# A change to a kernel

A Trainium2 kernel in raw Bass for eight cores. Each change is traced through the code before it is run; then its result is given, and at the end why.

## The inputs

From the reference program:

~~~python
kernel_name = 'mk_xattn_ffn_d1_seqx_r4_f18d63'
~~~

The reference program's inputs, by name, type and shape, before any split over the cores:

~~~text
x: float32 [32, 112, 256]
ctx_1024: float32 [32, 375, 256]
L0_xattn_ln_l_w: float32 [256]
L0_xattn_ln_l_b: float32 [256]
L0_xattn_ln_c_w: float32 [256]
L0_xattn_ln_c_b: float32 [256]
L0_xattn_Wq: float32 [256, 1024]
L0_xattn_Wkv: float32 [256, 2048]
L0_xattn_Wo: float32 [1024, 256]
L0_xattn_bo: float32 [256]
L0_ffn_w1_w: float32 [1024, 256]
L0_ffn_w1_s: float32 [1024]
L0_ffn_w2_w: float32 [1024, 256]
L0_ffn_w2_s: float32 [1024]
L0_ffn_h1_w: float32 [1024, 1024]
L0_ffn_h1_s: float32 [1024]
L0_ffn_h2_w: float32 [1024, 1024]
L0_ffn_h2_s: float32 [1024]
L0_ffn_w3_w: float32 [256, 1024]
L0_ffn_w3_s: float32 [256]
~~~

## The kernel

This version passes the check below. Parts that the changes do not touch are left out, as marked.

~~~python
from contextlib import ExitStack
import numpy as np
import concourse.bass as bass
from concourse import mybir
ALU = mybir.AluOpType
ACT = mybir.ActivationFunctionType
F32 = mybir.dt.float32
F32R = mybir.dt.float32r
I32 = mybir.dt.int32
U16 = mybir.dt.uint16
CORES = 8
B, NQ, DIM = 32, 112, 256
E = B // CORES
SK, H, D = 375, 16, 64
INNER = H * D
HID = 1024
P = 128
KC = DIM // P
SC, SP_ = 3, SK // 3
SKE = SK + 1
PAIRS = H // 2
QUADS = H // 4
# ... lines 23 to 26 left out
CLIP = 11.0
MAGIC = 1597463007.0
NEWTON = 3
ROWS = E * NQ
EARLY_ROWS = (E - 1) * NQ
HC = HID // P
# ... lines 33 to 36 left out
LOOK = 1024
# ... lines 38 to 44 left out
def units_of_iteration(e):
# ... lines 46 to 48 left out
    for j in range(QUADS):
        units += [("K", e + 1, 2 * j), ("K", e + 1, 2 * j + 1)]
        if j:
            units.append(("O", e, j - 1))
        if j == 1:
            units += [("V", e + 1) + hc for hc in V_LOW]
        if e == E - 2 and 2 <= j < E:
            units.append(("T", j - 2))
    units += [("V", e + 1, 1, 0), ("V", e + 1, 1, 1)]
    if e == E - 2:
        units.append(("Z", 0))
    units += [("O", e, 3), ("V", e + 1, 1, 2)]
    if e < E - 2:
        units += [("X", e + 2, k) for k in range(KC)]
    return units + [("W", e)]
PROLOGUE = ([("X", 0, k) for k in range(KC)] + [("K", 0, m) for m in range(PAIRS)]
            + [("V", 0) + hc for hc in V_LOW + V_HIGH[:1]] + [("L", k) for k in range(KC)]
            + [("V", 0) + hc for hc in V_HIGH[1:]] + [("Q", m) for m in range(PAIRS)] + [("X", 1, k) for k in range(KC)])
FF_UNITS = ([(g, m) for m in range(HC) for g in "GH"] + [("M", m) for m in range(HC - 1)] + [("Z", 1)]
            + [("M", HC - 1)] + [("N", m) for m in range(HC)] + [("F", r) for r in range(E)])
ORDER = PROLOGUE + [u for e in range(E) for u in units_of_iteration(e)] + FF_UNITS
PLACE = {u: n for n, u in enumerate(ORDER)}
assert len(PLACE) == len(ORDER)
# ... lines 72 to 85 stand in the diff
    eps, minus_half, one_half_more = const[0], const[1], const[2]
    pool_ops = nc.gpsimd
    pool_ops.tensor_tensor(v, var, eps, ALU.add).then_inc(newton, 1)
    pool.wait_ge(newton, first + 1)
    pool_ops.tensor_tensor(h, v, minus_half, ALU.mult).then_inc(newton, 1)
    pool_ops.tensor_scalar(out.bitcast(I32), v.bitcast(I32), -0.5, MAGIC, ALU.mult, ALU.add).then_inc(newton, 1)
    for k in range(NEWTON):
# ... lines 93 to 100 left out
        last = k == NEWTON - 1
        pool_ops.tensor_tensor(out, out, t, ALU.mult).then_inc(done if last else newton, 1)
NEWTON_OPS = 3 + 4 * NEWTON - 1
def inverse_root_on_vector(nc, dve, out, var, work, newton, first, done):
# ... lines 105 to 109 left out
    for k in range(NEWTON):
# ... lines 111 to 116 left out
        last = k == NEWTON - 1
        nc.vector.scalar_tensor_tensor(out=out, in0=t, scalar=1.5, in1=out, op0=ALU.add, op1=ALU.mult
                                       ).then_inc(done if last else newton, 1)
VECTOR_OPS = 3 + 3 * NEWTON - 1
def inverse_root_of_column(nc, dve, out, var, work, newton, first, done):
# ... lines 122 to 126 left out
    for k in range(NEWTON):
# ... lines 128 to 131 left out
        last = k == NEWTON - 1
        nc.vector.scalar_tensor_tensor(out=out, in0=t, scalar=1.5, in1=out, op0=ALU.add, op1=ALU.mult
                                       ).then_inc(done if last else newton, 1)
COLUMN_OPS = 3 + 2 * NEWTON - 1
def program(nc, io, out):
    ff_copy = nc.dram_tensor("ff_copy", [P, FF_COLS], F32, kind="Internal").ap()
    with ExitStack() as ctx:
# ... lines 139 to 141 left out
        place = {"next": base}
        def size(shape):
            return 4 * int(np.prod(shape[1:]))
        def sb(name, shape, dt=F32):
            at = place["next"]
            place["next"] = at + (size(shape) + 31) // 32 * 32
            assert place["next"] <= base + 53000 * 4, (name, place["next"] - base)
            return nc.alloc_sbuf_tensor_at(name, shape, dt, offset=at)
        def over(start, *tensors):
            at, made = start, []
            for name, shape, dt in tensors:
                made.append(nc.alloc_sbuf_tensor_at(name, shape, dt, offset=at))
                at += (size(shape) + 31) // 32 * 32
            return made, at
        def sem(name):
            return ctx.enter_context(nc.semaphore(name))
        wkv_at = place["next"]
        wkv_hi = sb("wkv_hi", [P, KC, 2 * INNER], F32R)
        wkv_lo = sb("wkv_lo", [P, KC, 2 * INNER], F32R)
        wo_hi = sb("wo_hi", [P, PAIRS, DIM], F32R)
        wo_lo = sb("wo_lo", [P, PAIRS, DIM], F32R)
        ctx_at = place["next"]
        ctx_in = sb("ctx_in", [SP_, SC, DIM])
        ctx_n = sb("ctx_n", [SP_, SC, DIM])
        ctx_f = sb("ctx_f", [P, KC, SK])
        ctx_end = place["next"]
# ... lines 168 to 177 stand in the diff
        v_at = place["next"]
        v = sb("v", [SP_, SC, H, D1])
        probs_at = place["next"]
        probs = sb("probs", [SP_, 2, SC, 4 * NQ])
        o = sb("o", [NQ, 2, 4 * D])
        oT_hi = sb("oT_hi", [P, PAIRS, NQ], F32R)
        oT_lo = sb("oT_lo", [P, PAIRS, NQ], F32R)
        v_end = place["next"]
# ... lines 186 to 191 left out
        ff_scales = s1, s2, t1, t2 = [sb(name, [P, HC]) for name in FF_SCALES]
        stats = sb("stats", [P, SC, 6])
        mv = sb("mv", [P, SC, 2])
        rstd = sb("rstd", [P, SC, 1])
# ... lines 196 to 231 left out
        def early_part(name, chunks):
            first = W_FIRST[name]
            return early[:, first:first + W_COLS[name]].rearrange("p (k n) -> p k n", k=chunks)
        w1, w2, h1 = early_part("w1", KC), early_part("w2", KC), early_part("h1", HC)
        banks = ctx.enter_context(nc.psum_tensor("banks", [P, 8, 512], F32))
        scores, mixed = banks[:, SCORES:MIXED, :], banks[:, MIXED:, :]
        kv_in = [sem("kv_in%d" % n) for n in range(KV_PARTS)]
        wo_in, wq_in, bo_in, s3_in = sem("wo_in"), sem("wq_in"), sem("bo_in"), sem("s3_in")
        lnc_in, lnl_in = sem("lnc_in"), sem("lnl_in")
        scales_in, scaled = sem("scales_in"), sem("scaled")
        heads = [sem("head%d" % n) for n in range(KV_PARTS)]
        tails = [sem("tail%d" % n) for n in range(KV_PARTS)]
        wq_head, wq_cut = sem("wq_head"), sem("wq_cut")
        wo_head, wo_cut = sem("wo_head"), sem("wo_cut")
        set_up, ident_set, zeros_set = sem("set_up"), sem("ident_set"), sem("zeros_set")
        ctx0_loaded = [sem("ctx0_loaded%d" % c) for c in range(SC)]
        ctx_loaded, x_loaded = sem("ctx_loaded"), sem("x_loaded")
        stats_done, mv_ready, rstd_ready, ctx_normed = sem("stats_done"), sem("mv_ready"), sem("rstd_ready"), sem("ctx_normed")
        x_stats_done, x_mv_ready, x_rstd_ready = sem("x_stats_done"), sem("x_mv_ready"), sem("x_rstd_ready")
        x_normed1, x_normed2, x_biased = sem("x_normed1"), sem("x_normed2"), sem("x_biased")
        newton, column_newton, vector_newton = sem("newton"), sem("column_newton"), sem("vector_newton")
# ... lines 253 to 259 stand in the diff
            "x1_ready", "x1_stats", "x1_mv", "x1_rstd", "x1_normed"))
        ff_copied, early_in, h2_in, w3_in = sem("ff_copied"), sem("early_in"), sem("h2_in"), sem("w3_in")
        looked, low_ready, inexact_set = sem("looked"), sem("low_ready"), sem("inexact_set")
        gated_heads, hidden_heads, hidden_ready = sem("gated_heads"), sem("hidden_heads"), sem("hidden_ready")
        scaled_rows, summed, stored = sem("scaled_rows"), sem("summed"), sem("stored")
        emptied = {"A": act_emptied, "D": dve_emptied, "Y": x1_ready}
        def wait_ready(eng, unit):
            eng.wait_ge(unit_ready, PLACE[unit] + 1)
        def wait_emptied(eng, unit, engine):
            eng.wait_ge(emptied[engine], count(engine, unit))
        def bank(unit):
# ... lines 271 to 277 stand in the diff
                return mixed[:, 0, :]
            return banks[:, FF_BANKS[FF_UNITS.index(unit) % 8], :]
        GATED, MIDDLE, LAST = 0, HC, 2 * HC
        with nc.Block() as block:
            @block.sync
            def _(sp):
                def load_ctx(e):
                    sp.wait_ge(ctx_normed, e * SC)
                    sp.dma_start(ctx_in[:], io["ctx"][e]).then_inc(ctx_loaded, 16)
                def load_kv(n):
                    w = slice(n * KV_COLS, (n + 1) * KV_COLS)
                    sp.dma_start(raw_kv[:, :, w], io["wkv"][:, :, w]).then_inc(kv_in[n], 16)
                def copy_ff(first, end):
                    sp.dma_start(ff_copy[:, first:end], io["ff"][:, first:end]).then_inc(ff_copied, 16)
                for c in range(SC):
                    sp.dma_start(ctx_in[:, c, :], io["ctx"][0, :, c, :]).then_inc(ctx0_loaded[c], 16)
                load_kv(0)
                for t, name in ((lnc_w, "lnc_w"), (lnc_b, "lnc_b")):
                    sp.dma_start(t[:], io[name]).then_inc(lnc_in, 16)
                sp.dma_start(x[:], io["x"].rearrange("e n d -> n e d")).then_inc(x_loaded, 16)
# ... lines 298 to 300 left out
                sp.dma_start(raw_q[:], io["wq"]).then_inc(wq_in, 16)
                load_ctx(1)
                sp.dma_start(raw_o[:], io["wo"]).then_inc(wo_in, 16)
                sp.dma_start(bo_rows[:], io["bo"].partition_broadcast(P)).then_inc(bo_in, 16)
                sp.dma_start(s3_rows[:], io["s3"].partition_broadcast(P)).then_inc(s3_in, 16)
                for t, name in zip(ff_scales, FF_SCALES):
                    sp.dma_start(t[:], io[name]).then_inc(scales_in, 16)
# ... lines 308 to 310 left out
                for n in range(KV_PARTS):
                    sp.wait_ge(tails[n], 1)
                sp.wait_ge(wo_cut, 1)
                wait_ready(sp, ("Q", PAIRS - 1))
                sp.wait_ge(ff_copied, 32)
                sp.dma_start(early[:], ff_copy[:, 0:EARLY]).then_inc(early_in, 16)
                load_ctx(3)
                sp.wait_ge(early_in, 16)
                copy_ff(EARLY, FF_COLS)
                sp.wait_ge(ff_copied, 48)
# ... lines 321 to 327 stand in the diff
                roots_done = {"n": 0}
                def roots(out, mean_var, n, ready, at_least, done):
                    pool.wait_ge(ready, at_least)
                    inverse_root(nc, pool, out[:], mean_var[:, :, 1:2], [const[:, 0:n, k:k + 1] for k in range(3)],
                                 [work[:, 0:n, k:k + 1] for k in range(3)], newton, NEWTON_OPS * roots_done["n"], done)
# ... lines 333 to 352 stand in the diff
                    nc.gpsimd.tensor_tensor(wkv_lo[:, :, w], raw_kv[:, :, w], wkv_hi[:, :, w], ALU.subtract
                                            ).then_inc(tails[n], 1)
                nc.gpsimd.memset(ident[:], 0.0).then_inc(ident_set, 1)
                pool.wait_ge(ident_set, 1)
                nc.gpsimd.affine_select(out=ident[:], in_=ident[:], compare_op=ALU.not_equal, fill=1.0,
                                        base=0, pattern=[[-1, P]], channel_multiplier=1).then_inc(ident_set, 1)
                for k, c in enumerate((EPS, -0.5, 1.5)):
                    nc.gpsimd.memset(const[:, :, k:k + 1], c).then_inc(set_up, 1)
# ... lines 361 to 370 stand in the diff
                tail(2)
                roots(x_rstd2, x_mv2, E, x_mv_ready, 2 * E, x_rstd_ready)
                pool.wait_ge(wq_head, 1)
# ... lines 374 to 393 stand in the diff
                    for _ in range(n):
                        nc.tensor.matmul(mixed[:, 1, 0:P], ident[:], ident[:], start=True, stop=True)
                def open_unit(unit):
                    before = None
# ... lines 398 to 405 stand in the diff
                        wait_emptied(pe, before, readers(before)[-1])
                    return bank(unit)
                def in_three(out, terms, start=True, stop=True):
                    passes = [(a, b) for sh, sl, mh, ml in terms for a, b in ((sh, mh), (sh, ml), (sl, mh))]
                    for n, (a, b) in enumerate(passes):
                        last = nc.tensor.matmul(out, a, b, start=start and n == 0, stop=stop and n == len(passes) - 1)
                    return last
                def transpose_ctx(e):
                    for k in range(KC):
                        ps = open_unit(("X", e, k))
                        if k == 0:
                            pe.wait_ge(ctx_normed, SC * (e + 1))
                        for c in range(SC):
                            last = nc.tensor.transpose(ps[:, c * SP_:(c + 1) * SP_], ctx_n[:, c, k * P:(k + 1) * P],
                                                       ident[0:SP_, 0:SP_])
                        last.then_inc(unit_ready, 1)
                def transpose_latents():
                    for k in range(KC):
                        ps = open_unit(("L", k))
                        pe.wait_ge(x_normed2, E)
                        for e in range(E):
                            last = nc.tensor.transpose(ps[:, e * NQ:(e + 1) * NQ], x_n2[:, e, k * P:(k + 1) * P],
                                                       ident[0:NQ, 0:NQ])
                        last.then_inc(unit_ready, 1)
                def project_k(e, pairs):
                    spaces = [open_unit(("K", e, m)) for m in pairs]
                    for k in range(KC):
                        if 0 in pairs:
                            wait_emptied(pe, ("X", e, k), "D")
                        for m, ps in zip(pairs, spaces):
                            w = slice(m * P, (m + 1) * P)
                            last = in_three(ps[:, 0:SKE], [(wkv_hi[:, k, w], wkv_lo[:, k, w], ctxT_hi[:, k, :], ctxT_lo[:, k, :])],
                                            start=k == 0, stop=k == KC - 1)
                            if k == KC - 1:
                                last.then_inc(unit_ready, 1)
                def project_v(e, half, c):
                    w = slice(INNER + half * 512, INNER + (half + 1) * 512)
                    ps = open_unit(("V", e, half, c))
                    s = slice(c * SP_, (c + 1) * SP_)
                    in_three(ps[0:SP_, :], [(ctxT_hi[:, k, s], ctxT_lo[:, k, s], wkv_hi[:, k, w], wkv_lo[:, k, w])
                                            for k in range(KC)]).then_inc(unit_ready, 1)
                def project_q(m):
                    ps = open_unit(("Q", m))
                    w = slice(m * P, (m + 1) * P)
                    for k in range(KC):
                        if m == 0:
                            pe.wait_ge(x_split, k + 1)
                        last = in_three(ps[:, 0:ROWS], [(wq_hi[:, k, w], wq_lo[:, k, w], xT_hi[:, k, :], xT_lo[:, k, :])],
# ... lines 454 to 473 stand in the diff
                            wait_emptied(pe, ("V", e) + hc, readers(("V", e) + hc))
                    if j >= 2:
                        wait_emptied(pe, ("O", e, j - 2), "D")
                    elif e:
                        if j == 1:
# ... lines 479 to 485 stand in the diff
                        for c in range(SC):
                            last = nc.tensor.matmul(mixed[0:NQ, j % 2, h * D1:(h + 1) * D1],
                                                    probs[:, j % 2, c, h * NQ:(h + 1) * NQ], v[:, c, 4 * j + h, :],
                                                    start=c == 0, stop=c == SC - 1)
                    last.then_inc(mixed_ready, 1)
                def transpose_o(e, j):
                    ps = bank(("O", e, j))
                    pe.wait_ge(o_normed, QUADS * e + j + 1)
                    for n in range(2):
                        last = nc.tensor.transpose(ps[:, n * NQ:(n + 1) * NQ], o[:, j % 2, n * P:(n + 1) * P],
                                                   ident[0:NQ, 0:NQ])
                    last.then_inc(unit_ready, 1)
                def project_o(e, pairs):
                    ps = bank(("W", e))
                    wait_emptied(pe, ("O", e, max(QUADS - 2, pairs[-1] // 2)), "D")
                    last = in_three(ps[0:NQ, 0:DIM], [(oT_hi[:, m, :], oT_lo[:, m, :], wo_hi[:, m, :], wo_lo[:, m, :])
                                                      for m in pairs], start=0 in pairs, stop=PAIRS - 1 in pairs)
                    if PAIRS - 1 in pairs:
                        last.then_inc(unit_ready, 1)
                def transpose_rows(e):
                    ps = open_unit(("T", e))
                    pe.wait_ge(x1_normed, e + 1)
                    for k in range(KC):
                        last = nc.tensor.transpose(ps[:, k * NQ:(k + 1) * NQ], x1_n[:, e, k * P:(k + 1) * P],
                                                   ident[0:NQ, 0:NQ])
                    last.then_inc(unit_ready, 1)
                def sum_low_bits(i):
                    ps = open_unit(("Z", i)) if i == 0 else open_ff(("Z", i))
                    pe.wait_ge(low_ready, i + 1)
# ... lines 515 to 525 stand in the diff
                        wait_emptied(pe, ("W", E - 1), "Y")
                    else:
                        before = FF_UNITS[n - 8]
                        wait_emptied(pe, before, readers(before))
                    return bank(unit)
                def iteration(e):
                    for j in range(QUADS):
# ... lines 533 to 564 left out
                def last_attention_and_first_products(exact):
# ... lines 566 to 591 left out
                    before, now = slice(0, EARLY_ROWS), slice(EARLY_ROWS, ROWS)
# ... lines 593 to 596 left out
                    wait_emptied(pe, ("T", e), "A")
                    for u in gates[0:2]:
                        gate_unit(u, now, (0,))
                    wait_emptied(pe, ("T", e), "D")
                    for n, u in enumerate(gates):
# ... lines 602 to 605 left out
                        else:
                            gate_unit(u, slice(0, ROWS)).then_inc(unit_ready, 1)
                    hidden("M", h1, act_a, GATED, w_of, x_of)
                def hidden(name, w, part, ready, w_of, x_of):
                    for ms in [(0, 1)] + [(m,) for m in range(2, HC)]:
# ... lines 611 to 613 left out
                        for k in range(HC):
                            if ms[0] == 0:
                                pe.wait_ge(hidden_ready, ready + k + 1)
# ... lines 617 to 620 left out
                def last_products(exact):
# ... lines 622 to 633 left out
                    pe.wait_ge(hidden_ready, LAST + HC)
                    for r in range(E):
                        for k in range(HC // 2, HC):
                            last = down(r, k)
                        last.then_inc(unit_ready, 1)
# ... lines 639 to 642 left out
                pe.wait_ge(zeros_set, 2)
# ... lines 644 to 647 left out
                for n, hc in enumerate(V_LOW + V_HIGH):
                    if n % SC == 0:
                        pe.wait_ge(tails[2 + n // SC], 1)
                    project_v(0, *hc)
                    if n == SC:
                        transpose_latents()
                pe.wait_ge(wq_cut, 1)
# ... lines 655 to 661 stand in the diff
                low = pe.value_load(inexact[0:1, 0:1])
                with pe.If(low > 0):
                    last_attention_and_first_products(exact=False)
                with pe.Else():
# ... lines 666 to 675 left out
            def _(act):
                def empty_ctx(e):
                    for k in range(KC):
                        wait_ready(act, ("X", e, k))
                        nc.scalar.activation(ctx_f[:, k, :], bank(("X", e, k))[:, 0:SK], ACT.Identity,
# ... lines 681 to 687 stand in the diff
                        wait_ready(act, u)
                        nc.scalar.copy(v[:, c, 8 * half:8 * half + 8, 0:D],
                                       bank(u)[0:SP_, :].rearrange("p (h d) -> p h d", d=D)).then_inc(act_emptied, 1)
                def empty_o(e, j):
                    wait_ready(act, ("O", e, j))
                    nc.scalar.copy(oT_hi[:, 2 * j:2 * j + 2, :],
# ... lines 694 to 703 stand in the diff
                                   bank(("T", e))[:, 0:KC * NQ].rearrange("p (k n) -> p k n", n=NQ)).then_inc(act_emptied, 1)
                def head(n):
                    act.wait_ge(kv_in[n], 16)
                    w = slice(n * KV_COLS, (n + 1) * KV_COLS)
                    nc.scalar.copy(wkv_hi[:, :, w], raw_kv[:, :, w]).then_inc(heads[n], 1)
                act.wait_ge(exp_loaded, 1)
                nc.scalar.activation(idle[:], idle[:], ACT.Exp).then_inc(exp_loaded, 1)
# ... lines 711 to 713 left out
                head(0)
                act.wait_ge(lnc_in, 32)
                empty_ctx(0)
                head(1)
                head(2)
                act.wait_ge(lnl_in, 32)
                nc.scalar.mul(lnl_w[:], lnl_w[:], float(D) ** -0.5).then_inc(scaled, 1)
                nc.scalar.mul(lnl_b[:], lnl_b[:], float(D) ** -0.5).then_inc(scaled, 1)
                for m in range(PAIRS):
# ... lines 723 to 725 left out
                    if m == 5:
                        act.wait_ge(wq_in, 16)
                        nc.scalar.copy(wq_hi[:], raw_q[:]).then_inc(wq_head, 1)
                for n, hc in enumerate(V_LOW + V_HIGH):
                    empty_v(("V", 0) + hc)
                    if n == SC:
                        act.wait_ge(scaled, 2)
                        for k in range(KC):
                            wait_ready(act, ("L", k))
                            nc.scalar.activation(xT_f[:, k, :], bank(("L", k))[:, 0:ROWS], ACT.Identity,
                                                 scale=lnl_w[:, k:k + 1], bias=lnl_b[:, k:k + 1]).then_inc(act_emptied, 1)
                for m in range(PAIRS):
                    wait_ready(act, ("Q", m))
                    nc.scalar.copy(q_full[:, m, :], bank(("Q", m))[:, 0:ROWS]).then_inc(act_emptied, 1)
                    if m == 2:
                        act.wait_ge(wo_in, 16)
                        nc.scalar.copy(wo_hi[:], raw_o[:]).then_inc(wo_head, 1)
# ... lines 743 to 770 left out
                def silu(m):
                    wait_ready(act, ("G", m))
                    if m >= 2:
                        wait_emptied(act, ("H", m - 2), "D")
                    nc.scalar.activation(gate[:, m % 2, :], bank(("G", m))[:, 0:ROWS], ACT.Silu,
                                         scale=s1[:, m:m + 1]).then_inc(act_emptied, 1)
                def gated_head(m):
                    wait_emptied(act, ("H", m), "D")
                    nc.scalar.copy(a_hi[:, m, :], full[:, m % 2, :]).then_inc(gated_heads, 1)
# ... lines 780 to 785 left out
                for name, s, stage in (("M", t1, MIDDLE), ("N", t2, LAST)):
                    for m in range(HC):
                        wait_ready(act, (name, m))
                        act.wait_ge(hidden_ready, stage + m - 1)
                        nc.scalar.activation(full[:, m % 2, :], bank((name, m))[:, 0:ROWS], ACT.Gelu,
                                             scale=s[:, m:m + 1]).then_inc(act_emptied, 1)
# ... lines 792 to 796 left out
            def _(dve):
                def ctx_stats(e):
                    if e:
                        dve.wait_ge(ctx_loaded, 16 * e)
                    for c in range(SC):
                        if e == 0:
                            dve.wait_ge(ctx0_loaded[c], 16)
                        nc.vector.bn_stats(stats[0:SP_, c, :], ctx_in[:, c, :]).then_inc(stats_done, 1)
                    dve.wait_ge(stats_done, SC * (e + 1))
                    for c in range(SC):
                        nc.vector.bn_aggr(mv[0:SP_, c, :], stats[0:SP_, c, :]).then_inc(mv_ready, 1)
                def normalise_ctx(e):
                    if e:
                        dve.wait_ge(rstd_ready, e)
                        wait_ready(dve, ("X", e - 1, KC - 1))
                    else:
                        dve.wait_ge(mv_ready, SC)
# ... lines 814 to 816 left out
                    for c in range(SC):
                        nc.vector.tensor_scalar(ctx_n[:, c, :], ctx_in[:, c, :], mv[0:SP_, c, 0:1], rstd[0:SP_, c, :],
                                                ALU.subtract, ALU.mult).then_inc(ctx_normed, 1)
                def split_ctx(e, chunks=range(KC)):
                    for k in chunks:
                        wait_emptied(dve, ("X", e, k), "A")
                        nc.vector.tensor_copy(ctxT_hi[:, k, 0:SK], ctx_f[:, k, :]).then_inc(head_done, 1)
                        dve.wait_ge(head_done, KC * e + k + 1)
                        nc.vector.tensor_tensor(ctxT_lo[:, k, 0:SK], ctx_f[:, k, :], ctxT_hi[:, k, 0:SK],
                                                ALU.subtract).then_inc(dve_emptied, 1)
# ... lines 827 to 831 left out
                    for e in range(E):
                        nc.vector.bn_aggr(mean_var[0:NQ, e, :], x_stats[0:NQ, e, :]).then_inc(x_mv_ready, 1)
                def normalise_latents(out, source, turn, mean_var, root, done):
                    dve.wait_ge(x_rstd_ready, turn + 1)
# ... lines 836 to 846 stand in the diff
                        wait_ready(dve, u)
                        nc.vector.tensor_copy(v[:, c, 8 * half:8 * half + 8, 0:D],
                                              bank(u)[0:SP_, :].rearrange("p (h d) -> p h d", d=D)
                                              ).then_inc(dve_emptied, 1)
                def tail_o(e, j):
                    u = ("O", e, j)
                    wait_emptied(dve, u, "A")
                    ps = bank(u)[:, 0:2 * NQ].rearrange("p (m n) -> p m n", n=NQ)
# ... lines 855 to 864 stand in the diff
                    ps = mixed[0:NQ, j % 2, 0:4 * D1].rearrange("p (h d) -> p h d", d=D1)
                    nc.vector.reciprocal(rden[:, j % 2], ps[:, :, D:D1]).then_inc(rden_ready, 1)
                    dve.wait_ge(rden_ready, n)
                    nc.vector.tensor_tensor(o[:, j % 2, :].rearrange("p (h d) -> p h d", d=D),
                                            ps[:, :, 0:D], rden[:, j % 2].to_broadcast([NQ, 4, D]), ALU.mult
                                            ).then_inc(o_normed, 1)
                def finish(e):
                    wait_ready(dve, ("W", e))
                    if e == 0:
                        dve.wait_ge(x_biased, E)
                    nc.vector.tensor_tensor(x[:, e, :], bank(("W", e))[0:NQ, 0:DIM], x[:, e, :], ALU.add).then_inc(x1_ready, 1)
                def normalise_rows(e):
# ... lines 877 to 884 left out
                    nc.vector.tensor_scalar(x1_n[:, e, :], x[:, e, :], x_mv[0:NQ, 0, 0:1], x_rstd[0:NQ, 0, :],
                                            ALU.subtract, ALU.mult).then_inc(x1_normed, 1)
                def tail_rows(e):
                    wait_emptied(dve, ("T", e), "A")
                    s = slice(e * NQ, (e + 1) * NQ)
                    nc.vector.tensor_tensor(f_lo[:, :, s], bank(("T", e))[:, 0:KC * NQ].rearrange("p (k n) -> p k n", n=NQ),
                                            f_hi[:, :, s], ALU.subtract).then_inc(dve_emptied, 1)
                def look(n, weights):
                    half = weights.bitcast(U16).rearrange("p (n w) -> p n w", w=2)[:, :, 0]
                    nc.vector.tensor_reduce(low_parts[:, n:n + 1], half, mybir.AxisListType.X, ALU.max).then_inc(looked, 1)
# ... lines 895 to 898 left out
                def look_late(n):
# ... lines 900 to 902 left out
                    if n < HC:
                        part = h2_tile[:, n, :]
                    else:
                        rows = LOOK // DIM
                        part = w3_tile[:, (n - HC) * rows:(n - HC + 1) * rows, :].rearrange("p k n -> p (k n)")
# ... lines 908 to 913 left out
                def set_inexact(i):
                    wait_ready(dve, ("Z", i))
                    nc.vector.tensor_copy(inexact[0:1, i:i + 1], bank(("Z", i))[0:1, 0:1]).then_inc(dve_emptied, 1)
                    wait_emptied(dve, ("Z", i), "D")
                    nc.vector.memset(idle[:], 0.0).then_inc(inexact_set, 1)
                def tail(n):
                    dve.wait_ge(heads[n], 1)
                    w = slice(n * KV_COLS, (n + 1) * KV_COLS)
                    nc.vector.tensor_tensor(wkv_lo[:, :, w], raw_kv[:, :, w], wkv_hi[:, :, w], ALU.subtract
# ... lines 923 to 929 left out
                normalise_ctx(0)
                dve.wait_ge(x_loaded, 16)
                latent_stats(x)
                split_ctx(0, range(1))
# ... lines 934 to 947 stand in the diff
                ctx_stats(1)
                empty_v(("V", 0, 1, 0))
                for k in range(KC):
                    wait_emptied(dve, ("L", k), "A")
                    nc.vector.tensor_copy(xT_hi[:, k, :], xT_f[:, k, :]).then_inc(x_head, 1)
                    dve.wait_ge(x_head, k + 1)
                    nc.vector.tensor_tensor(xT_lo[:, k, :], xT_f[:, k, :], xT_hi[:, k, :], ALU.subtract).then_inc(x_split, 1)
                normalise_ctx(1)
                dve.wait_ge(wo_head, 1)
                nc.vector.tensor_tensor(wo_lo[:], raw_o[:], wo_hi[:], ALU.subtract).then_inc(wo_cut, 1)
                split_ctx(1)
# ... lines 959 to 966 stand in the diff
                            if j == 0:
                                ctx_stats(e + 2)
                            if j == 1:
                                normalise_ctx(e + 2)
# ... lines 971 to 1013 left out
                def gated(m):
                    wait_ready(dve, ("H", m))
                    wait_emptied(dve, ("G", m), "A")
                    if m >= 2:
                        dve.wait_ge(hidden_ready, GATED + m - 1)
                    nc.vector.scalar_tensor_tensor(out=full[:, m % 2, :], in0=bank(("H", m))[:, 0:ROWS], scalar=s2[:, m:m + 1],
                                                   in1=gate[:, m % 2, :], op0=ALU.mult, op1=ALU.mult).then_inc(dve_emptied, 1)
# ... lines 1021 to 1032 left out
                for name, dst, stage in (("M", act_b, 0), ("N", act_a, 1)):
                    for m in range(HC):
                        wait_emptied(dve, (name, m), "A")
                        nc.vector.tensor_copy(dst[0][:, m, :], full[:, m % 2, :]).then_inc(hidden_heads, 1)
                        dve.wait_ge(hidden_heads, HC * stage + m + 1)
# ... lines 1038 to 1047 left out
                for r in range(E):
                    wait_ready(dve, ("F", r))
                    nc.vector.tensor_tensor(y[:, r, :], bank(("F", r))[0:NQ, 0:DIM], s3_rows[0:NQ, :], ALU.mult
                                            ).then_inc(dve_emptied, 1)
                    wait_emptied(dve, ("F", r), "D")
# ... lines 1053 to 1082 left out
~~~

## The check

Each version is built for the chip and then run in the instruction-level simulator with its race detector on. The run must end, and the outputs must be finite and agree with the reference within bounds. A version can fail by a data race, a semaphore race, a deadlock, NaN or inf, wrong values, a read of memory that it has not written, or a refusal by the build. The simulator fills memory that was never written with NaN and refuses most reads of bytes that still belong to an earlier tile.

## Change 1, to the kernel above

~~~diff
--- before.py
+++ after.py
@@ -72,14 +72,15 @@
 def readers(unit):
     if unit[0] == "V":
         return "D" if unit[2:] in ((0, 1), (1, 0)) else "A"
-    return {"X": "AD", "L": "A", "Q": "A", "K": "AD", "O": "AD", "W": "Y", "T": "AD", "Z": "D",
+    return {"X": "AD", "L": "A", "Q": "A", "K": "A", "O": "AD", "W": "Y", "T": "AD", "Z": "D",
             "G": "A", "H": "D", "M": "A", "N": "A", "F": "D"}[unit[0]]
 def count(engine, unit):
     return sum(engine in readers(u) for u in ORDER[:PLACE[unit] + 1])
 WIDE = PROLOGUE[:PROLOGUE.index(("Q", 0))]
 RING = [u for u in ORDER if (u[0] in "XLQKVT" or u == ("Z", 0)) and u not in WIDE]
-SCORES, MIXED = 3, 6
-FF_BANKS = ([(len(RING) - 3) % 3, (len(RING) - 2) % 3, SCORES, SCORES + 1, SCORES + 2, MIXED + 1, MIXED, (len(RING) - 1) % 3])
+RINGS, SCORES, MIXED = 2, 2, 6
+PIECES = 3
+FF_BANKS = ([(len(RING) - 2) % RINGS] + list(range(SCORES, MIXED)) + [MIXED + 1, MIXED, (len(RING) - 1) % RINGS])
 assert sorted(FF_BANKS) == list(range(8))
 def inverse_root(nc, pool, out, var, const, work, newton, first, done):
     v, h, t = work[0], work[1], work[2]
@@ -168,10 +169,8 @@
         ctxT_hi = sb("ctxT_hi", [P, KC, SKE], F32R)
         ctxT_lo = sb("ctxT_lo", [P, KC, SKE], F32R)
         k_at = place["next"]
-        k_hi = sb("k_hi", [P, PAIRS, SK], F32R)
-        k_lo = sb("k_lo", [P, PAIRS, SK], F32R)
-        q_hi = sb("q_hi", [P, PAIRS, 2 * NQ], F32R)
-        q_lo = sb("q_lo", [P, PAIRS, 2 * NQ], F32R)
+        keys = sb("keys", [P, PAIRS, SK])
+        place["next"] = max(place["next"], k_at + 4 * ROWS * (2 * HC + 4))
         k_end = place["next"]
         q_full_at = place["next"]
         q_full = sb("q_full", [P, PAIRS, ROWS])
@@ -253,7 +252,6 @@
         ctx0_rstd, exp_loaded = sem("ctx0_rstd"), sem("exp_loaded")
         unit_ready, act_emptied, dve_emptied = sem("unit_ready"), sem("act_emptied"), sem("dve_emptied")
         head_done, x_head, x_split = sem("head_done"), sem("x_head"), sem("x_split")
-        q_heads, q_ready = sem("q_heads"), sem("q_ready")
         scores_ready, exp_done, clipped = sem("scores_ready"), sem("exp_done"), sem("clipped")
         mixed_ready, rden_ready, o_normed = sem("mixed_ready"), sem("rden_ready"), sem("o_normed")
         x1_ready, x1_stats, x1_mv, x1_rstd, x1_normed = (sem(n) for n in (
@@ -271,7 +269,7 @@
             if unit in WIDE:
                 return banks[:, WIDE.index(unit) % 8, :]
             if unit in RING:
-                return banks[:, RING.index(unit) % 3, :]
+                return banks[:, RING.index(unit) % RINGS, :]
             if unit[0] == "O":
                 return mixed[:, unit[2] % 2, 4 * D1:]
             if unit[0] == "W":
@@ -321,7 +319,7 @@
                 wait_ready(sp, ("V", E - 1, 1, SC - 1))
                 sp.dma_start(h2_tile[:], ff_copy[:, W_FIRST["h2"]:W_FIRST["w3"]].rearrange("p (k n) -> p k n", k=HC)
                              ).then_inc(h2_in, 16)
-                sp.wait_ge(q_ready, 2 * E * QUADS)
+                sp.wait_ge(scores_ready, PIECES * E * QUADS)
                 sp.dma_start(w3_tile[:], ff_copy[:, W_FIRST["w3"]:].rearrange("p (k n) -> p k n", k=HC)).then_inc(w3_in, 16)
             @block.gpsimd
             def _(pool):
@@ -333,20 +331,6 @@
                     roots_done["n"] += 1
                 def ctx_roots(e):
                     roots(rstd, mv, SC, mv_ready, SC * (e + 1), rstd_ready)
-                def split_q(e, j):
-                    if e:
-                        pool.wait_ge(scores_ready, 12 * (e - 1) + SC * (j + 1))
-                    else:
-                        wait_emptied(pool, ("Q", 2 * j + 1), "A")
-                    m = slice(2 * j, 2 * j + 2)
-                    parts = [(slice(h * D, (h + 1) * D), m, slice(h * NQ, (h + 1) * NQ)) for h in range(2)]
-                    for n, s in enumerate(parts):
-                        nc.gpsimd.tensor_copy(q_hi[s], q_full[s[0], m, e * NQ:(e + 1) * NQ]).then_inc(q_heads, 1)
-                        pool.wait_ge(q_heads, 2 * (QUADS * e + j) + n + 1)
-                    for n, s in enumerate(parts):
-                        nc.gpsimd.tensor_tensor(q_lo[s], q_full[s[0], m, e * NQ:(e + 1) * NQ], q_hi[s], ALU.subtract
-                                                ).then_inc(q_ready, 1)
-                        pool.wait_ge(q_ready, 2 * (QUADS * e + j) + n + 1)
                 def tail(n):
                     pool.wait_ge(heads[n], 1)
                     w = slice(n * KV_COLS, (n + 1) * KV_COLS)
@@ -361,10 +345,8 @@
                 for t in (ctxT_hi, ctxT_lo):
                     nc.gpsimd.memset(t[:, :, SK:SKE].bitcast(F32), 0.0).then_inc(zeros_set, 1)
                 nc.gpsimd.memset(ones[:], 1.0).then_inc(set_up, 1)
-                for t in (q_hi, q_lo):
-                    nc.gpsimd.memset(t[:].bitcast(F32), 0.0).then_inc(zeros_set, 1)
                 nc.gpsimd.memset(v[:, :, :, D:D1], 1.0).then_inc(zeros_set, 1)
-                pool.wait_ge(zeros_set, 5)
+                pool.wait_ge(zeros_set, 3)
                 tail(0)
                 pool.wait_ge(set_up, 4 + 3)
                 roots(x_rstd, x_mv, E, x_mv_ready, E, x_rstd_ready)
@@ -374,20 +356,13 @@
                 nc.gpsimd.tensor_tensor(wq_lo[:], raw_q[:], wq_hi[:], ALU.subtract).then_inc(wq_cut, 1)
                 ctx_roots(1)
                 pool.wait_ge(rstd_ready, 1)
-                for j in range(QUADS):
-                    split_q(0, j)
                 ctx_roots(2)
                 pool.wait_ge(bo_in, 16)
                 pool.wait_ge(x_normed1, E)
                 for e in range(E):
                     nc.gpsimd.tensor_tensor(x[:, e, :], x[:, e, :], bo_rows[0:NQ, :], ALU.add).then_inc(x_biased, 1)
                 pool.wait_ge(x_biased, E)
-                for e in range(E - 1):
-                    for j in range(QUADS):
-                        split_q(e + 1, j)
-                        if j == 0 and 0 < e < E - 2:
-                            ctx_roots(e + 2)
-                            pool.wait_ge(rstd_ready, e + 2)
+                ctx_roots(3)
             @block.tensor
             def _(pe):
                 def warm(n):
@@ -398,8 +373,8 @@
                     if unit in WIDE:
                         if WIDE.index(unit) >= 8:
                             before = WIDE[WIDE.index(unit) - 8]
-                    elif RING.index(unit) >= 3:
-                        before = RING[RING.index(unit) - 3]
+                    elif RING.index(unit) >= RINGS:
+                        before = RING[RING.index(unit) - RINGS]
                     else:
                         before = [u for n, u in enumerate(WIDE) if n % 8 == RING.index(unit)][-1]
                     if before is not None:
@@ -454,20 +429,28 @@
                                         start=k == 0, stop=k == KC - 1)
                     last.then_inc(unit_ready, 1)
                 def qk(e, j):
-                    pe.wait_ge(q_ready, 2 * (QUADS * e + j + 1))
-                    wait_emptied(pe, ("K", e, 2 * j + 1), "D")
+                    for m in (2 * j, 2 * j + 1):
+                        wait_emptied(pe, ("Q", m), "A")
+                        wait_emptied(pe, ("K", e, m), "A")
                     if e == 0 and j == 0:
                         wait_emptied(pe, ("V", 0, 1, 0), "D")
                         wait_emptied(pe, ("V", 0, 1, SC - 1), "A")
+                    def head(n, h, c):
+                        rows = slice(h * D, (h + 1) * D)
+                        at = (2 * (c % 2) + n) * NQ
+                        return nc.tensor.matmul(scores[0:SP_, 1 + h if c == 2 else 3 * h, at:at + NQ],
+                                                keys[rows, 2 * j + n, c * SP_:(c + 1) * SP_],
+                                                q_full[rows, 2 * j + n, e * NQ:(e + 1) * NQ], start=True, stop=True)
+                    before = PIECES * (QUADS * e + j)
                     for c in range(SC):
-                        if e or j:
-                            pe.wait_ge(exp_done, 12 * e + 3 * j + c - 3 + 1)
-                        s = slice(c * SP_, (c + 1) * SP_)
+                        if before and c != 1:
+                            pe.wait_ge(exp_done, before - 1 if c == 0 else before)
                         for n in range(2):
-                            m = 2 * j + n
-                            last = in_three(scores[0:SP_, c, n * 2 * NQ:(n + 1) * 2 * NQ],
-                                            [(k_hi[:, m, s], k_lo[:, m, s], q_hi[:, m, :], q_lo[:, m, :])])
-                        last.then_inc(scores_ready, 1)
+                            upper, lower = head(n, 0, c), head(n, 1, c)
+                        if c == 1:
+                            upper.then_inc(scores_ready, 1)
+                        if c:
+                            lower.then_inc(scores_ready, 1)
                 def pv(e, j, between=None):
                     if j == 0 or j == 2:
                         for hc in V_LOW[1:] if j == 0 else (V_HIGH[0], V_HIGH[2]):
@@ -479,7 +462,7 @@
                             wait_emptied(pe, ("O", e - 1, 3), "D")
                         else:
                             wait_emptied(pe, ("W", e - 1), "Y")
-                    pe.wait_ge(clipped, 12 * e + 3 * j + SC)
+                    pe.wait_ge(clipped, 2 * (QUADS * e + j + 1))
                     for h in range(4):
                         if h == 2 and between is not None:
                             transpose_o(e, between)
@@ -515,11 +498,11 @@
                     nc.tensor.matmul(ps[0:1, 0:1], low_seen[:, i:i + 1], ones[:], start=True, stop=True).then_inc(unit_ready, 1)
                 def open_ff(unit):
                     n = FF_UNITS.index(unit)
-                    if n in (0, 1, 7):
-                        before = RING[-1 if n == 7 else n - 3]
+                    if n in (0, 7):
+                        before = RING[-1 if n == 7 else -2]
                         wait_emptied(pe, before, readers(before)[-1])
                     elif n < 5:
-                        pe.wait_ge(exp_done, 12 * E)
+                        pe.wait_ge(exp_done, PIECES * QUADS * E)
                     elif n == 5:
                         wait_emptied(pe, ("O", E - 1, 3), "D")
                     elif n == 6:
@@ -655,7 +638,7 @@
                 for m in range(PAIRS):
                     project_q(m)
                 transpose_ctx(1)
-                pe.wait_ge(zeros_set, 5)
+                pe.wait_ge(zeros_set, 3)
                 for e in range(E - 1):
                     iteration(e)
                 pe.wait_ge(inexact_set, 1)
@@ -681,7 +664,7 @@
                                              scale=lnc_w[:, k:k + 1], bias=lnc_b[:, k:k + 1]).then_inc(act_emptied, 1)
                 def empty_k(e, m):
                     wait_ready(act, ("K", e, m))
-                    nc.scalar.copy(k_hi[:, m, :], bank(("K", e, m))[:, 0:SK]).then_inc(act_emptied, 1)
+                    nc.scalar.copy(keys[:, m, :], bank(("K", e, m))[:, 0:SK]).then_inc(act_emptied, 1)
                 def empty_v(u):
                     half, c = u[2:]
                     if readers(u) == "A":
@@ -694,10 +677,15 @@
                                    bank(("O", e, j))[:, 0:2 * NQ].rearrange("p (m n) -> p m n", n=NQ)
                                    ).then_inc(act_emptied, 1)
                 def exps(e, j):
-                    for c in range(SC):
-                        act.wait_ge(scores_ready, 12 * e + 3 * j + c + 1)
-                        nc.scalar.activation(probs[:, j % 2, c, :], scores[0:SP_, c, 0:4 * NQ], ACT.Exp
-                                             ).then_inc(exp_done, 1)
+                    p = probs[:, j % 2].rearrange("p c (n h q) -> p h c n q", n=2, h=2)
+                    ready = PIECES * (QUADS * e + j)
+                    for h in range(2):
+                        act.wait_ge(scores_ready, ready + h + 1)
+                        nc.scalar.activation(p[:, h, 0:2], scores[0:SP_, 3 * h, 0:4 * NQ].rearrange("p (c n q) -> p c n q", c=2, n=2),
+                                             ACT.Exp).then_inc(exp_done, 1)
+                    act.wait_ge(scores_ready, ready + PIECES)
+                    third = scores[0:SP_, 1:3, 0:2 * NQ].rearrange("p h (n q) -> p h n q", n=2)
+                    nc.scalar.activation(p[:, :, 2], third, ACT.Exp).then_inc(exp_done, 1)
                 def empty_rows(e):
                     wait_ready(act, ("T", e))
                     nc.scalar.copy(f_hi[:, :, e * NQ:(e + 1) * NQ],
@@ -836,11 +824,6 @@
                     for e in range(E):
                         nc.vector.tensor_scalar(out[:, e, :], source[:, e, :], mean_var[0:NQ, e, 0:1], root[0:NQ, e, :],
                                                 ALU.subtract, ALU.mult).then_inc(done, 1)
-                def tail_k(e, m):
-                    u = ("K", e, m)
-                    wait_emptied(dve, u, "A")
-                    nc.vector.tensor_tensor(k_lo[:, m, :], bank(u)[:, 0:SK], k_hi[:, m, :], ALU.subtract
-                                            ).then_inc(dve_emptied, 1)
                 def empty_v(u):
                     half, c = u[2:]
                     if readers(u) == "D":
@@ -855,10 +838,12 @@
                     nc.vector.tensor_tensor(oT_lo[:, 2 * j:2 * j + 2, :], ps, oT_hi[:, 2 * j:2 * j + 2, :],
                                             ALU.subtract).then_inc(dve_emptied, 1)
                 def clip(e, j):
-                    for c in range(SC):
-                        dve.wait_ge(exp_done, 12 * e + 3 * j + c + 1)
-                        nc.vector.tensor_scalar(probs[:, j % 2, c, :], probs[:, j % 2, c, :], float(np.exp(-CLIP)),
-                                                float(np.exp(CLIP)), ALU.max, ALU.min).then_inc(clipped, 1)
+                    done = PIECES * (QUADS * e + j)
+                    for chunks, n in ((slice(0, 2), 2), (slice(2, 3), 3)):
+                        dve.wait_ge(exp_done, done + n)
+                        part = probs[:, j % 2, chunks, :].rearrange("p c w -> p (c w)")
+                        nc.vector.tensor_scalar(part, part, float(np.exp(-CLIP)), float(np.exp(CLIP)), ALU.max, ALU.min
+                                                ).then_inc(clipped, 1)
                 def norm_o(e, j):
                     n = QUADS * e + j + 1
                     dve.wait_ge(mixed_ready, n)
@@ -934,14 +919,10 @@
                 latent_means(0, x_mv)
                 split_ctx(0, range(1, KC))
                 tail(1)
-                for m in range(2):
-                    tail_k(0, m)
                 normalise_latents(x_n1, x, 0, x_mv, x_rstd, x_normed1)
                 dve.wait_ge(x_normed1, E)
                 latent_stats(x_n1)
                 latent_means(1, x_mv2)
-                for m in range(2, PAIRS):
-                    tail_k(0, m)
                 tail(3)
                 empty_v(("V", 0, 0, 1))
                 normalise_latents(x_n2, x_n1, 1, x_mv2, x_rstd2, x_normed2)
@@ -959,8 +940,6 @@
                 for e in range(E - 1):
                     for j in range(QUADS):
                         clip(e, j)
-                        tail_k(e + 1, 2 * j)
-                        tail_k(e + 1, 2 * j + 1)
                         if j:
                             tail_o(e, j - 1)
                         if e + 2 < E:
~~~

### Trace

1. The hunks, in order.
- `readers("K")` goes from "AD" to "A". The ring shrinks from 3 banks to 2, scores take banks 2..5, mixed stays 6..7, `PIECES = 3`, and `FF_BANKS` is rebuilt.
- `k_hi/k_lo/q_hi/q_lo` give way to `keys` (F32) and a padded region.
- `q_heads`/`q_ready` are removed, and `bank()` uses `RINGS`.
- The SP wait before the w3 load moves to `scores_ready` 48.
- Pool loses `split_q` and two zero memsets. `zeros_set` goes 5 to 3, and `ctx_roots(3)` moves.
- `open_unit`, `qk`, the `pv` wait and `open_ff` change on PE.
- `empty_k` and `exps` change on ACT.
- `tail_k` goes and `clip` changes on DVE.

2. Banks. `FF_BANKS` = [(L-2)%2, 2, 3, 4, 5, 7, 6, (L-1)%2], with L the ring length. The two ring entries are 0 and 1 in some order, so the assert holds. `WIDE` holds 2 X, 8 K, 3 V low, 1 V high, 2 L and 2 V high, 18 units. Numbers 10..13 sit in banks 2..5, L in 6 and 7, and the last two V units in 0 and 1. Ring units 0 and 1 wait on wide units 16 and 17. Is bank 2, new to scores, free at `qk(0,0)`? It held wide unit 10, a low V unit. The waits on V(0,1,0) "D" and V(0,1,2) "A" come later on both queues in unit order, so every V reader has finished. Closed.

3. Counts after `readers` changes. `count("D", ...)` no longer includes K, and the DVE calls to `tail_k` that incremented `dve_emptied` are all removed: m 0..1, 2..7, and two per quad. The remaining DVE units keep their order. The wait written in `project_k` itself is on X "D". `qk` now waits on K "A" for both pairs. Consistent.

4. Space. `keys` is 8*375*4 = 12000 bytes and the region is padded to 4*448*20 = 35840 bytes, against 2*12000 + 2*7168 = 38336 before. The total shrinks, so no sum is needed.

5. Who writes `keys` and `q_full` before `qk`? `nc.scalar.copy(keys[:, m, :], ...)` increments `act_emptied`. `q_full[:, m, :]` comes from the Q copy, and `wait_emptied(pe, ("Q", m), "A")` covers it. Both are F32, as are probs and v in the existing product. Slices 0:64 and 64:128 start at legal row positions, and the output is 125 partitions by 112 columns. Dropping the zero-padded q halves is right, since each product now contracts only its own 64 rows. Does ACT overwrite `keys[:, 2j]` for e+1 before `qk(e,j)` has read it? It needs K(e+1,2j) ready. The PE iteration body is left out, but it is unchanged and had the same requirement for `k_hi`. The Trainium skill's TensorE page says matmuls start and complete in program order, so the unit's increment orders the read.

6. Row tiles. The Trainium skill's PSUM page warns that two row tiles writing one bank and quadrant collide. Here h=0 (rows 0..63) writes score slots 0 (c=0,1) and 1 (c=2), and h=1 writes slots 3 and 2. No slot is shared by the two row tiles. Each product is one matmul with start and stop. Clearing bits for a neighbour in the bank leaves its data, and nothing accumulates. Closed.

7. Layout. For c=0,1, `at` = (2c+n)*112, read as `(c n q)`. For c=2, `at` = n*112, read from slots 1:3 as h, n, q. The destination splits 448 as (n h q), so head index is 2n+h. `pv` pairs block h' with head 4j+h', and pair 2j+n holds heads 4j+2n+h. They match. Output shapes are [125,2,2,112] each time, equal to the inputs.

8. Semaphores, first trip e=0, j=0. At c=1 upper(n=1) gives `scores_ready` 1 and lower gives 2; c=2 lower gives 3. ACT waits 1 (slot 0 complete), 2 (slot 3 complete), 3 (slots 1 and 2 complete, because the upper c=2 product precedes in PE completion order). Trip j=1: before=3, c=0 waits `exp_done` 2, meaning exps of slots 0 and 3 are finished; c=2 waits 3, the third exp. Middle e=2, j=1: before=27, waits 26 and 27. Last e=3, j=3: before=45, waits 44 and 45, and ends at 48. While ACT reads slot 0, PE writes only 3, 1 and 2, so no bank is shared.

9. `clip`: exp 2 finished gives c 0 and 1 for both h, which part one touches. The third exp writes only c=2 meanwhile. Part two waits for 3. There are two increments per quad, 32 in total, and `pv` waits 2*(4e+j+1): 2 first, 32 last. `probs[j%2]` is rewritten only after a score increment of `qk(e,j)`, later than the old first one, so reuse is no looser.

10. Pool. Zero increments are now ctxT twice and v once, 3, matching both waits; the wait for 2 still names the ctxT memsets. The roots order is x, x2, ctx 1, 2, 3, so Newton counts are unchanged. Can `ctx_roots(3)` overwrite `work` or `rstd` too early, now without splits in between? It waits `mv_ready` 12, which DVE reaches from `ctx_stats(3)` at e=1, j=0, after `normalise_ctx(2)` waited `rstd_ready` 2. Ordered by that chain, and `x_biased` precedes it without needing it.

11. FF openings. n=0 waits RING[-2], n=7 waits RING[-1], n=1..4 wait `exp_done` 48, which is the true total. H0 (n=1) is now in a score bank and needs `qk(3,3)` issued before it. Could early rows of H0 be opened inside the last attention? `before, now = slice(0, EARLY_ROWS), ...` is defined after the left-out attention block, so the partial products using `before` most plausibly follow it. The exact lines are left out.

12. The w3 load now waits for all scores, 48, reachable only in the last attention, where previously Pool could finish in iteration 2. A DVE look at w3 placed before `clip(3,3)` would block. Those calls are left out. Z(1) sits after M(6) in `FF_UNITS`, which suggests a late need. The move itself is right, since PE now reads `q_full` until then.

13. Ring of two. `project_k` opens two consecutive ring units and waits for the two before them. That fits two slots exactly; it never holds a third. After V(e+1,0,2), K 4 and 5 need V(0,1) "D" and V(0,2) "A"; before, only V(0,1) and older. Whether ACT empties V(0,2) before an exp that PE issues later is in left-out lines. No printed line shows a cycle.

14. Weighing. The printed semaphores, layouts, banks and row tiles all close. The riskiest new access is the paired row-tile writes to the score banks, closed by `1 + h if c == 2 else 3 * h` and by `pe.wait_ge(exp_done, before - 1 if c == 0 else before)`. What remains is possible deadlock from tighter ring reuse, H0's new wait or the later w3 load. None is shown, so the forecast is a pass.

Verdict before the run: it passes the check (chance of passing: 79 in 100).

### Result

The version passed the check. It also gave the right result on a Trainium2 chip.

## Why change 1 passed

A near version failed with a data race:

~~~text
PsumBankConflict: PSUM bank conflict (core 0): PE WRITE(banks) and the earlier PE WRITE(banks) both use PSUM bank 3, partitions 0-31, and nothing orders them: the earlier instruction is PE instruction #178 and engine PE is only synchronized with PE instructions through #165. PSUM collision: two Tensor Engine matmuls from different row tiles (stationary operands at SBUF partitions 0 and 64, tiling mode 64x128) write the same PSUM bank quadrant (partitions 0-124 and 0-124) without ordering. The PE array runs different row tiles of one tiling mode concurrently; on trn2 this is NRT error 1004 (PSUM_COLLISION) at 4 or more fp32 columns per matmul and silently wrong sums at 1-2 columns.
[cut]
~~~

From that version to this one (the hunks that bear on the fault; 6 others are left out):

~~~diff
--- before.py
+++ after.py
@@ -79,7 +79,7 @@
 WIDE = PROLOGUE[:PROLOGUE.index(("Q", 0))]
 RING = [u for u in ORDER if (u[0] in "XLQKVT" or u == ("Z", 0)) and u not in WIDE]
-SCORES, MIXED = 3, 6
-FINISHED = (0, 2, 1)
-FF_BANKS = ([(len(RING) - 3) % 3, (len(RING) - 2) % 3, SCORES, SCORES + 1, SCORES + 2, MIXED + 1, MIXED, (len(RING) - 1) % 3])
+RINGS, SCORES, MIXED = 2, 2, 6
+PIECES = 3
+FF_BANKS = ([(len(RING) - 2) % RINGS] + list(range(SCORES, MIXED)) + [MIXED + 1, MIXED, (len(RING) - 1) % RINGS])
 assert sorted(FF_BANKS) == list(range(8))
 def inverse_root(nc, pool, out, var, const, work, newton, first, done):
@@ -438,17 +438,17 @@
                     def head(n, h, c):
                         rows = slice(h * D, (h + 1) * D)
-                        return nc.tensor.matmul(scores[0:SP_, c, (2 * n + h) * NQ:(2 * n + h + 1) * NQ],
+                        at = (2 * (c % 2) + n) * NQ
+                        return nc.tensor.matmul(scores[0:SP_, 1 + h if c == 2 else 3 * h, at:at + NQ],
                                                 keys[rows, 2 * j + n, c * SP_:(c + 1) * SP_],
                                                 q_full[rows, 2 * j + n, e * NQ:(e + 1) * NQ], start=True, stop=True)
-                    if e or j:
-                        pe.wait_ge(exp_done, 12 * e + 3 * j)
-                    for i in range(2 * SC):
-                        n = i // SC
-                        upper = head(n, 0, i % SC)
-                        lower = head(n, 1, (i + 2) % SC)
-                        if i == 4:
-                            lower.then_inc(scores_ready, 1)
-                        if i == 5:
+                    before = PIECES * (QUADS * e + j)
+                    for c in range(SC):
+                        if before and c != 1:
+                            pe.wait_ge(exp_done, before - 1 if c == 0 else before)
+                        for n in range(2):
+                            upper, lower = head(n, 0, c), head(n, 1, c)
+                        if c == 1:
                             upper.then_inc(scores_ready, 1)
+                        if c:
                             lower.then_inc(scores_ready, 1)
                 def pv(e, j, between=None):
@@ -678,8 +678,13 @@
                                    ).then_inc(act_emptied, 1)
                 def exps(e, j):
-                    for n, c in enumerate(FINISHED):
-                        act.wait_ge(scores_ready, 12 * e + 3 * j + n + 1)
-                        nc.scalar.activation(probs[:, j % 2, c, :], scores[0:SP_, c, 0:4 * NQ], ACT.Exp
-                                             ).then_inc(exp_done, 1)
+                    p = probs[:, j % 2].rearrange("p c (n h q) -> p h c n q", n=2, h=2)
+                    ready = PIECES * (QUADS * e + j)
+                    for h in range(2):
+                        act.wait_ge(scores_ready, ready + h + 1)
+                        nc.scalar.activation(p[:, h, 0:2], scores[0:SP_, 3 * h, 0:4 * NQ].rearrange("p (c n q) -> p c n q", c=2, n=2),
+                                             ACT.Exp).then_inc(exp_done, 1)
+                    act.wait_ge(scores_ready, ready + PIECES)
+                    third = scores[0:SP_, 1:3, 0:2 * NQ].rearrange("p h (n q) -> p h n q", n=2)
+                    nc.scalar.activation(p[:, :, 2], third, ACT.Exp).then_inc(exp_done, 1)
                 def empty_rows(e):
                     wait_ready(act, ("T", e))
~~~

The riskiest place is the pair of half-height products in `qk`. The keys of one head start at partition 0 and those of the other at 64, so they are different row tiles. The PE may run these concurrently and nothing orders their writes.

The line that keeps them apart is `scores[0:SP_, 1 + h if c == 2 else 3 * h, at:at + NQ]`. `h=0` writes only slots 0 and 1 (banks 2 and 3), and `h=1` writes only slots 3 and 2 (banks 5 and 4), in every quad.

The near version indexed the slot by `c` alone, with `SCORES = 3`, so both heads shared each bank. There `head(0, 0, 0)` at `i=0` and `head(0, 1, 0)` at `i=1` both write bank 3. Staggering by `(i + 2) % SC` changed the issue order but added no wait. The message gives bank 3, stationary partitions 0 and 64, and output partitions 0-124. It numbers only the earlier instruction, #178, so it does not show which two of the bank 3 products it caught.

The rule is in the message and in the Trainium skill's PSUM page, which also measures the collision on trn2.

The regrouped `exps` reads the new layout correctly. The wait on `before - 1` or `before` protects slots that are still being read.

The trace in hindsight. The forecast was right, and step 6 decided it by separating the row tiles by bank. Step 8 closed bank reuse by `exp_done`.

Step 12 is false in "A DVE look at w3 placed before `clip(3,3)` would block": `qk(3,3)` waits for K, Q and `exp_done` 44 and 45, so the score total of 48 never needs `clip(3,3)`. A look directly before `clip(3,3)` would only delay. Whether one before an earlier clip could block depends on left-out lines.

Step 12's "The move itself is right" rests on the left-out placement of `w3_tile`. Step 11 rests on the left-out attention block and step 13 on left-out ACT order. Step 9's reuse of `probs` also needs the left-out iteration order. The pass settles the deadlock doubts in steps 11, 12 and 13.

To carry over. When full-height matmuls are split into halves whose operands start at partitions 0 and 64, list the PSUM bank and quadrant that each half writes: two row tiles of one tiling mode need separate banks or quadrants, or a wait or an explicit drain between them, and staggered issue order provides none of these.
